# A change to a kernel

A Trainium2 kernel in raw Bass for eight cores. Each change is traced through the code before it is run; then its result is given, and at the end why.

## The inputs

From the reference program:

~~~python
kernel_name = 'mk_seq_preln_d1_jaxref_r8_61cbba'
_drawn_inputs = setup_inputs
def setup_inputs(seed: int=0):
    np.random.seed(seed)
    _w = jnp.asarray
    def _L0_attn_setup():
        import jax, jax.numpy as jnp
        import numpy as np
        B, S, D = (4, 256, 128)
        H, K = (16, 64)
        EPS = 0.001
        key = jax.random.key(seed)
        ks = jax.random.split(key, 11)
        s = 0.02
        return {'x': jax.random.normal(ks[0], (B, S, D), jnp.float32), 'Wq': jax.random.normal(ks[1], (D, H, K), jnp.float32) * s, 'bq': jnp.zeros((H, K), jnp.float32), 'Wk': jax.random.normal(ks[2], (D, H, K), jnp.float32) * s, 'bk': jnp.zeros((H, K), jnp.float32), 'Wv': jax.random.normal(ks[3], (D, H, K), jnp.float32) * s, 'bv': jnp.zeros((H, K), jnp.float32), 'Wo': jax.random.normal(ks[4], (H, K, D), jnp.float32) * s, 'bo': jnp.zeros((D,), jnp.float32), 'gamma': jnp.ones((D,), jnp.float32), 'beta': jnp.zeros((D,), jnp.float32)}
    _L0_attn_in = _L0_attn_setup()
    def _L0_ffn_setup():
        import jax, jax.numpy as jnp
        import numpy as np
        B, S, D = (4, 256, 128)
        EXP = 4
        H = EXP * D
        E = 8
        TOP_K = 2
        key = jax.random.key(seed)
        ks = jax.random.split(key, 8)
        scale1 = 1.0 / np.sqrt(D)
        scale2 = 1.0 / np.sqrt(H)
        x = jax.random.normal(ks[0], (B, S, D), dtype=jnp.float32)
        W1 = jax.random.uniform(ks[1], (E, D, H), jnp.float32, -scale1, scale1)
        b1 = jax.random.uniform(ks[2], (E, H), jnp.float32, -scale1, scale1)
        W2 = jax.random.uniform(ks[3], (E, H, D), jnp.float32, -scale2, scale2)
        b2 = jax.random.uniform(ks[4], (E, D), jnp.float32, -scale2, scale2)
        Wr = jax.random.uniform(ks[5], (D, E), jnp.float32, -scale1, scale1)
        br = jax.random.uniform(ks[6], (E,), jnp.float32, -scale1, scale1)
        return {'input_emb': x, 'W1': W1, 'b1': b1, 'W2': W2, 'b2': b2, 'Wr': Wr, 'br': br}
    _L0_ffn_in = _L0_ffn_setup()
    _d = {'L0_attn_x': _L0_attn_in['x'], 'L0_attn_Wq': _L0_attn_in['Wq'], 'L0_attn_bq': _L0_attn_in['bq'], 'L0_attn_Wk': _L0_attn_in['Wk'], 'L0_attn_bk': _L0_attn_in['bk'], 'L0_attn_Wv': _L0_attn_in['Wv'], 'L0_attn_bv': _L0_attn_in['bv'], 'L0_attn_Wo': _L0_attn_in['Wo'], 'L0_attn_bo': _L0_attn_in['bo'], 'L0_attn_gamma': _L0_attn_in['gamma'], 'L0_attn_beta': _L0_attn_in['beta'], 'L0_ffn_W1': _L0_ffn_in['W1'], 'L0_ffn_b1': _L0_ffn_in['b1'], 'L0_ffn_W2': _L0_ffn_in['W2'], 'L0_ffn_b2': _L0_ffn_in['b2'], 'L0_ffn_Wr': _L0_ffn_in['Wr'], 'L0_ffn_br': _L0_ffn_in['br']}
    _x0 = _d['L0_attn_x']
    _d['L0_attn_x'] = jax.random.normal(jax.random.fold_in(jax.random.key(seed), 1), (4, 1024, 128), dtype=_x0.dtype)
    del _x0
    return _d
def setup_inputs(seed=0):
    import zlib
    import numpy as np
    out = dict(_drawn_inputs(seed))
    spreads = {'L0_attn_bq': (0.0, 0.8),
     'L0_attn_bk': (0.0, 0.8),
     'L0_attn_bv': (0.0, 0.1),
     'L0_attn_bo': (0.0, 0.1),
     'L0_attn_gamma': (1.0, 0.2),
     'L0_attn_beta': (0.0, 0.1)}
    factors = {'L0_attn_Wq': 8.0,
     'L0_attn_Wk': 8.0,
     'L0_attn_Wv': 8.0,
     'L0_ffn_b1': 7.641,
     'L0_ffn_b2': 6.454}
    for name, (base, spread) in spreads.items():
        noise = np.random.default_rng([zlib.crc32(name.encode()), seed]).standard_normal(out[name].shape)
        drawn = base * np.exp(spread * noise) if base else spread * noise
        out[name] = jnp.asarray(drawn.astype(out[name].dtype))
    for name, factor in factors.items():
        out[name] = (out[name] * factor).astype(out[name].dtype)
    return out
~~~

## The kernel

This version passes the check below. Parts that the changes do not touch are left out, as marked.

~~~python
from contextlib import ExitStack
import numpy as np
import concourse.bass as bass
from concourse import mybir
ALU = mybir.AluOpType
ACT = mybir.ActivationFunctionType
AX = mybir.AxisListType
F32 = mybir.dt.float32
F16 = mybir.dt.float16
BF16 = mybir.dt.bfloat16
P = 128
CORES = 8
HEADS, HEAD = 16, 64
HK = HEADS * HEAD
EXPERTS, HIDDEN = 8, 512
PAIRS = HEADS // 2
KEYS, QUERIES = 1024, 512
KT, QT = KEYS // P, QUERIES // P
HALF = QUERIES // 2
HT = HALF // P
FC = HIDDEN // P
UNITS = EXPERTS * FC
ATTN_EPS, LN_EPS = 1e-3, 1e-5
SCALE = HEAD ** -0.5
HEADROOM = 8.0
# ... lines 26 to 28 left out
COLS = DUP0 + 4
G0, BETA0, BO0, BR0 = 0, P, 2 * P, 3 * P
ROWS = BR0 + EXPERTS
WF = 2 * P
SLOTS_STAGE = 4
LATE = 9
STEPS = 8
TOTAL = PAIRS * STEPS
LAG = 3
RING = 4
STACKS = 3
SPLIT = PAIRS - 2
def step_parts(g):
    p, s = divmod(g, STEPS)
    if p < SPLIT:
        return p, s // 4, range(2 * (s % 4), 2 * (s % 4) + 2), 0, QUERIES
    half, r = divmod(g - SPLIT * STEPS, STEPS)
    return SPLIT + r // 4, r // 2 % 2, range(4 * (r % 2), 4 * (r % 2) + 4), half * HALF, HALF
def closes(g):
    return step_parts(g)[2][-1] == KT - 1
CLOSING = [g for g in range(TOTAL) if closes(g)]
CLOSED = {(step_parts(g)[0], step_parts(g)[3] // HALF): n + 1 for n, g in enumerate(CLOSING)}
CLOSE_BANK = [6] * (2 * SPLIT) + [6, 5] * 3 + [6, 4]
FIRST_USE = {}
# ... lines 53 to 56 left out
FIRST = [(0, "k0"), (0, "q"), (0, "k1"), (1, "k0"), (1, "k1"), (1, "q"), (0, "v0")]
FIRST_BANK = [2, 3, 6, 7, 2, 3, 6]
BY_BANK6 = (0, "v1")
BY_POOL = FIRST[2:]
def through_bank7(g):
    p, s = divmod(g, STEPS)
    if p == 0:
        return [("proj", 2, "k0"), ("proj", 0, "v1"), ("rows", 0, 1), ("proj", 2, "k1"), ("proj", 2, "q"),
                ("proj", 1, "v0"), ("rows", 1, 0), ("proj", 1, "v1")][s]
    if p < SPLIT:
        return [("proj", p + 2, "k0"), ("rows", p, 1), ("proj", p + 2, "k1"), ("proj", p + 2, "q"),
                ("ctx", p - 1, 0), ("rows", p + 1, 0), ("proj", p + 1, "v0"), ("proj", p + 1, "v1")][s]
    return {0: ("rows", SPLIT, 1), 2: ("rows", SPLIT + 1, 0), 3: ("proj", SPLIT + 1, "v0"),
            4: ("proj", SPLIT + 1, "v1"), 5: ("rows", SPLIT + 1, 1), 6: ("ctx", SPLIT - 1, 0),
            8: ("ctx", SPLIT, 0), 11: CTX_BEHIND, 16: ("ctx", SPLIT, 1)}.get(g - SPLIT * STEPS)
CTX_BEHIND, LAST_USE = ("ctx", PAIRS - 1, 0), ("ctx", PAIRS - 1, 1)
PROJ = list(FIRST)
USES = [("proj",) + FIRST[3], ("rows", 0, 0)]
for _g in range(TOTAL + LAG):
    _u = through_bank7(_g)
    if _u:
        if _u[1:] != BY_BANK6:
            USES.append(_u)
        if _u[0] == "proj":
            PROJ.append(_u[1:])
USES.append(LAST_USE)
PROJ_AT = {what: i for i, what in enumerate(PROJ)}
LOW_AT = {what: i for i, what in enumerate(what for what in PROJ if what not in BY_POOL)}
ROWS_AT = {what[1:]: i for i, what in enumerate(u for u in USES if u[0] == "rows")}
CTX_AT = {what[1:]: i for i, what in enumerate(u for u in USES if u[0] == "ctx")}
FIRST_MAX, NATURAL_MAX = 8, 6
NATURAL = set(range(NATURAL_MAX)) | set(range(8, 12))
MAX_DONE = [8, 8, 9, 10, 12, 14, 15, 16]
MAX_FASTER = 44
def max_tiles(g):
    def done(i):
        if i < 0:
            return FIRST_MAX
        return MAX_DONE[i] if i < STEPS else min(i + 9 + max(0, min(i - MAX_FASTER, 4)), 8 * PAIRS)
    return range(done(g - 1), done(g))
UNIT, UNIT_BEFORE = {}, {}
_last = {}
def _take(use, unit):
    UNIT[use], UNIT_BEFORE[use] = unit, _last.get(unit)
    _last[unit] = use
for _m in range(FIRST_MAX):
    _take(("max", _m), 2 if _m % 2 == 0 else 0)
for _g in range(TOTAL):
    _units = (0, 2, 1) if any(max_tiles(i) for i in range(_g, TOTAL)) else (0, 1)
    for _u in [("scores", _g)] + [("max", m) for m in max_tiles(_g)]:
        _take(_u, min(_units, key=lambda unit: list(UNIT).index(_last[unit]) if unit in _last else -1))
def scores_first(g):
    return g == 1
def close_first(g):
    return g >= TOTAL - 4
def low_by_vector(g):
    return (STEPS <= g < MAX_FASTER and g % 4 == 3) or g in (53, 55, 56, 58, 60, 61, 63)
def lows_done(g, by_vector):
    return sum(1 for i in range(g + 1) if low_by_vector(i) == by_vector)
LOADS_BEHIND_ROWS = {STEPS - 2: (1, 2), 2 * STEPS - 3: (3, 4), 3 * STEPS - 3: (5, 6), 4 * STEPS - 3: (7, 8)}
LATE_STEP = {min(4 + 6 * i, 50): i for i in range(LATE)}
WARM = 20
WARM_BETWEEN = 3, 2
HLAG = 6
HBUF = 8
SLOTS = 2 * UNITS
LOGITS, LOGITS_SHIFTED, LOGITS_EXP, ROUTING = (2, 29), (3, 30), (4, 32), (6, 34)
ROUTING_REST, ROUTING_T, B2_TERM = (8, 35), (14, UNITS + 14), (16, UNITS + 16)
CONTEXT_LEFT, PAIR_BEFORE_LAST = {2: TOTAL - 2, 3: TOTAL - 1}, 4
LAST_CTX, LAST_OUT, NORM_B, RESIDUAL_B, NORMALISE_B, X2_B = 5, 8, 11, 17, 22, 25
X2_BANK = (3, 7)
HIGH_A, LOW_B, HIGH_C = 0, 32, 64
STACK_ROWS = HIGH_C + EXPERTS
ROUTING_STACK = HLAG + FC, 36
def hidden_low_by_vector(u):
    return u % 4 == 3
def hidden_lows(u, by_vector):
    return sum(1 for i in range(u + 1) if hidden_low_by_vector(i) == by_vector)
def build_program():
    nc = bass.Bass("TRN2", target_bir_lowering=False)
    dram = {}
    for name, shape in (("x", [P, KT, P]), ("w_first", [P, 3, WF]), ("w_rest", [P, 3, HK - WF]),
                        ("cols", [P, COLS]), ("rows", [1, ROWS]), ("wr", [P, EXPERTS]),
                        ("b2", [EXPERTS, P]), ("late", [LATE, P, HK])):
        dram[name] = nc.dram_tensor(name, shape, F32, kind="ExternalInput").ap()
    out = nc.dram_tensor("out", [P, QT, P], F32, kind="ExternalOutput").ap()
    stack = ExitStack()
    with stack:
        def sb(name, shape, dt):
            return stack.enter_context(nc.sbuf_tensor(name, shape, dt))
        def sem(name):
            return stack.enter_context(nc.semaphore(name))
        psum = stack.enter_context(nc.psum_tensor("psum", [P, 8, 512], F32))
        ident, ident16 = sb("ident", [P, P], F32), sb("ident16", [P, P], F16)
        xb = sb("xb", [P, KT, P], F32)
        xn = sb("xn", [P, KT, P], F32)
        xT_hi, xT_lo = sb("xT_hi", [P, KEYS], F16), sb("xT_lo", [P, KEYS], F16)
        cols = sb("cols_sb", [P, COLS], F32)
        rows = sb("rows_sb", [P, ROWS], F32)
        wr_sb, b2_sb = sb("wr_sb", [P, EXPERTS], F32), sb("b2_sb", [STACK_ROWS, P], F32)
        b2_stack = sb("b2_stack", [STACK_ROWS, P], F16)
        neg_half = sb("neg_half", [P, KT], F32)
# ... lines 159 to 171 left out
        rden = sb("rden", [P, 2, QT], F32)
        ctx = sb("ctx", [P, 2, QT, P], F32)
        cT_hi, cT_lo = sb("cT_hi", [P, PAIRS, QUERIES], F16), sb("cT_lo", [P, PAIRS, QUERIES], F16)
        y = sb("y", [P, QT, P], F32)
        st2, mv2 = sb("st2", [P, QT, 6], F32), sb("mv2", [P, 2, QT, 2], F32)
# ... lines 177 to 179 left out
        x2_hi, x2_lo = sb("x2_hi", [P, QUERIES], F16), sb("x2_lo", [P, QUERIES], F16)
        lg, lg2, ex, rest, wsel, rt = (sb(n, [P, QT, EXPERTS], F32)
                                       for n in ("lg", "lg2", "ex", "rest", "wsel", "rt"))
        top, rs = sb("top", [P, QT, 8], F32), sb("rs", [P, 2, QT], F32)
        rt_stack, rT = sb("rt_stack", [P, QT, STACK_ROWS], F16), sb("rT", [STACK_ROWS, QUERIES], F16)
        h32, h_lo = sb("h32", [P, HBUF, HALF], F32), sb("h_lo", [P, HBUF, HALF], F16)
        def high_half(ap):
            return ap.bitcast(BF16).rearrange("p (n two) -> p n two", two=2)[:, :, 1]
        s_x = [sem(f"x_loaded{i}") for i in range(2)]
        s_w0, s_w0r = sem("pair0_kq_weights_loaded"), sem("other_first_weights_loaded")
        s_table = sem("act_table_used")
        s_w1 = [sem(f"rest_of_{n}_weights_loaded") for n in "kqv"]
        s_cols, s_small = sem("bias_cols_loaded"), sem("small_loaded")
        s_late = [sem(f"late_loaded{i}") for i in range(SLOTS_STAGE)]
        s_ident16, s_b2_clear, s_b2_high, s_b2_low = (sem(n) for n in ("ident16_ready", "b2_cleared", "b2_hi_ready",
                                                                       "b2_lo_ready"))
        s_stack_clear, s_rt_high, s_rt_stack = (sem(n) for n in ("routing_stack_cleared", "routing_hi_ready",
                                                                 "routing_stack_ready"))
        s_ident0, s_ident, s_half = sem("ident_cleared"), sem("ident_ready"), sem("neg_half_ready")
        s_ones, s_one = sem("ones_rows_ready"), sem("ones_columns_ready")
        s_var, s_rstd = sem("ln1_variance"), sem("ln1_rstd")
        s_xn = sem("ln1_tile_done")
        s_xT, s_xTh, s_xTl = sem("xT_in_psum"), sem("xT_hi_ready"), sem("xT_lo_ready")
        s_w0h, s_w0l = sem("w0_hi_ready"), sem("w0_lo_ready")
        s_wh, s_whp, s_wl = sem("w_hi_ready"), sem("w_hi_by_gpsimd"), sem("w_lo_ready")
        s_lwh, s_lwl = sem("late_hi_ready"), sem("late_lo_ready")
        s_bo, s_beta = sem("bo_added"), sem("beta_added")
        s_pj, s_phi, s_plo = sem("projected"), sem("projection_hi"), sem("projection_lo")
        s_c32, s_plp = sem("projection_float32"), sem("projection_lo_by_gpsimd")
        s_kq = [sem(f"stacks_placed{b}") for b in range(STACKS)]
        s_lo1 = [sem(f"second_stacks_placed{b}") for b in range(STACKS)]
# ... lines 211 to 216 left out
        s_ct, s_cth, s_ctl = sem("ctx_transposed"), sem("ctx_T_hi"), sem("ctx_T_lo")
        s_wo, s_y = sem("attn_out_ready"), sem("attn_out_read")
        s_v2, s_r2, s_z = sem("ln_variance"), sem("ln_rstd"), sem("gamma_term_done")
        s_x1, s_x2 = sem("x1_ready"), sem("x2_ready")
# ... lines 221 to 225 left out
        s_hlp, s_hlv = sem("hidden_lo_by_gpsimd"), sem("hidden_lo_by_vector")
        s_w2, s_cb = sem("unit_multiplied"), sem("expert_added")
        s_out = [sem(f"out_stored{a}") for a in range(2)]
        s_ch = sem("vector_chain")
        def low_done(what):
            if what in BY_POOL:
                return s_plp, BY_POOL.index(what) + 1
            return s_plo, LOW_AT[what] + 1
        def projection_read(what):
            if what == (0, "k1"):
                return s_c32, 1
            return (s_phi, PROJ_AT[what] + 1) if what in BY_POOL else low_done(what)
        def unit_free(use):
            before = UNIT_BEFORE[use]
            return (s_exp, before[1] + 1) if before[0] == "scores" else (s_red, before[1] + 1)
        def unit_banks(use):
            return psum[:, 2 * UNIT[use]:2 * UNIT[use] + 2, :]
        def chunk32(k):
            return probs[:, 1 + k % 6 // 2, k % 2 * 512:(k % 2 + 1) * 512]
        def bank7_free(use):
            before = USES[USES.index(use) - 1]
            if before[0] == "proj":
                return projection_read(before[1:])
            if before[0] == "rows":
                return s_mr, ROWS_AT[before[1:]] + 1
            return s_ctl, CTX_AT[before[1:]] + 1
        def placed_before(pair):
            return pair // STACKS + 1
        def stacks_placed(pair):
            return s_kq[pair % STACKS], 16 * 8 * placed_before(pair)
        def second_stacks_placed(pair):
            return s_lo1[pair % STACKS], 16 * 2 * placed_before(pair)
        def proj_bank(i):
            if PROJ[i] == BY_BANK6:
                return 6
            return FIRST_BANK[i] if i < len(FIRST) else 7
        WHICH = {"k": 0, "q": 1, "v": 2}
        def ctx_queries(pair, half):
            return slice(0, QUERIES) if pair < SPLIT else slice(HALF * half, HALF * (half + 1))
        FIRST_PART = [(slice(0, 2), slice(P, WF)), (2, slice(0, WF))]
        def pair_bias(pair, piece):
            c = (BQ0 if piece[0] == "q" else BK0) + pair
            return cols[:, c:c + 1]
        def sync_program(sp):
            for i in range(2):
                sp.dma_start(xb[:, QT * i:QT * (i + 1), :], dram["x"][:, QT * i:QT * (i + 1), :]).then_inc(s_x[i], 16)
            sp.dma_start(stage[:, 0:2, 0:P], dram["w_first"][:, 0:2, 0:P]).then_inc(s_w0, 16)
            sp.dma_start(cols[:], dram["cols"]).then_inc(s_cols, 16)
            sp.dma_start(stage[:, 0:2, P:WF], dram["w_first"][:, 0:2, P:WF]).then_inc(s_w0r, 16)
            sp.dma_start(stage[:, 2, 0:WF], dram["w_first"][:, 2, :]).then_inc(s_w0r, 16)
            for n in range(3):
                sp.dma_start(stage[:, n, WF:HK], dram["w_rest"][:, n, :]).then_inc(s_w1[n], 16)
            def load_late(i):
                sp.dma_start(stage[:, (3 + i) % SLOTS_STAGE, :], dram["late"][i]).then_inc(s_late[(3 + i) % SLOTS_STAGE], 16)
            load_late(0)
            sp.dma_start(rows[:], dram["rows"].to_broadcast([P, ROWS])).then_inc(s_small, 16)
            sp.dma_start(wr_sb[:], dram["wr"]).then_inc(s_small, 16)
            sp.wait_ge(s_b2_clear, 1)
            for r in (HIGH_A, LOW_B, HIGH_C):
                sp.dma_start(b2_sb[r:r + EXPERTS, :], dram["b2"]).then_inc(s_small, 16)
            def place_k_high(pair):
                b = pair % STACKS
                sp.wait_ge(s_phi, PROJ_AT[pair, "k1"] + 1)
                for h in range(2):
                    r = slice(h * HEAD, (h + 1) * HEAD)
                    sp.dma_start(k_stack[0:HEAD, b, h, :], k_nat[r, pair % 2, 0, :]).then_inc(s_kq[b], 16)
                    sp.dma_start(k_stack[HEAD:P, b, h, :], k_nat[r, pair % 2, 0, :]).then_inc(s_kq[b], 16)
            def place_k_low(pair):
                b = pair % STACKS
                if pair == 0:
                    sp.wait_ge(*low_done((0, "k0")))
                sp.wait_ge(*low_done((pair, "k1")))
                for h in range(2):
                    sp.dma_start(k_one[0:HEAD, b, h, :],
                                 k_nat[h * HEAD:(h + 1) * HEAD, pair % 2, 1, :]).then_inc(s_lo1[b], 16)
            def place_q_high(pair):
                b = pair % STACKS
                sp.wait_ge(s_phi, PROJ_AT[pair, "q"] + 1)
                for h in range(2):
                    high = q_nat[h * HEAD:(h + 1) * HEAD, pair % 2, 0, :].unsqueeze(1).to_broadcast([HEAD, 2, QUERIES])
                    sp.dma_start(q_both[0:HEAD, b, h, :, :], high).then_inc(s_kq[b], 16)
            def place_q_low(pair):
                b = pair % STACKS
                sp.wait_ge(*low_done((pair, "q")))
                for h in range(2):
                    sp.dma_start(q_stack[HEAD:P, b, h, :],
                                 q_nat[h * HEAD:(h + 1) * HEAD, pair % 2, 1, :]).then_inc(s_kq[b], 16)
# ... lines 313 to 320 left out
            for g in range(TOTAL):
                use = through_bank7(g)
                if use and use[0] == "proj":
                    if use[2] == "k1":
                        if use[1] >= STACKS:
                            sp.wait_ge(s_S, STEPS * (use[1] - STACKS + 1))
                        place_k_high(use[1])
                        place_k_low(use[1])
                    if use[2] == "q" and use[1] >= 2:
                        place_q_high(use[1])
                        place_q_low(use[1])
                if g in LOADS_BEHIND_ROWS:
                    sp.wait_ge(s_row[0], 16 * (use[1] + 1))
                    for i in LOADS_BEHIND_ROWS[g]:
                        if i < SLOTS_STAGE:
                            sp.wait_ge(s_wl, i + 2)
                        else:
                            sp.wait_ge(s_lwl, i - SLOTS_STAGE + 1)
                        load_late(i)
            for a in range(2):
                sp.wait_ge(s_cb, EXPERTS * (a + 1))
                sp.dma_start(out[:, HT * a:HT * (a + 1), :], xb[:, HT * a:HT * (a + 1), :]).then_inc(s_out[a], 16)
            for a in range(2):
                sp.wait_ge(s_out[a], 16)
        def project(pe, what):
            i = PROJ_AT[what]
            pair, piece = what
            bank = proj_bank(i)
            hp = slice(pair * P, (pair + 1) * P)
            n = WHICH[piece[0]]
            wh, wl = w_hi[:, n, hp], w_lo[:, n, hp]
            if piece[0] == "v":
                for t in range(4):
                    c = slice((4 * int(piece[1]) + t) * P, (4 * int(piece[1]) + t + 1) * P)
                    o = psum[:, bank, t * P:(t + 1) * P]
                    pe.matmul(o, xT_hi[:, c], wh, start=True, stop=False)
                    pe.matmul(o, xT_hi[:, c], wl, start=False, stop=False)
                    ins = pe.matmul(o, xT_lo[:, c], wh, start=False, stop=True)
            else:
                c = slice(512, 1024) if piece[:2] == "k1" else slice(0, 512)
                pe.matmul(psum[:, bank, :], wh, xT_hi[:, c], start=True, stop=False)
                if what == (0, "k0"):
                    pe.wait_ge(s_w0l, 1)
                pe.matmul(psum[:, bank, :], wl, xT_hi[:, c], start=False, stop=False)
                if what in ((0, "k0"), (0, "k1")):
                    pe.wait_ge(s_xTl, 1 + int(piece[1]))
                ins = pe.matmul(psum[:, bank, :], wh, xT_lo[:, c], start=False, stop=True)
            ins.then_inc(s_pj, 1)
        def tensor_program(pe):
            pe.wait_ge(s_ident, 1)
            def keep_warm(n):
                for i in range(n):
                    pe.matmul(psum[:, 5, 0:P], ident[:], ident[:], start=True, stop=True)
# ... lines 374 to 380 left out
            def max_tile(m):
# ... lines 382 to 390 left out
                if UNIT_BEFORE["max", m]:
                    pe.wait_ge(*unit_free(("max", m)))
                for i in range(2):
                    ins = pe.matmul(unit_banks(("max", m))[:, i, :], q[:, t * P:(t + 1) * P],
                                    k[:, i * 512:(i + 1) * 512], start=True, stop=True)
                ins.then_inc(s_mx, 1)
            def rows_of_max(pair, h):
                pe.wait_ge(s_red, 8 * pair + 4 * h + 4)
                pe.wait_ge(*bank7_free(("rows", pair, h)))
                pe.transpose(psum[0:QT, 7, 0:P], mcol[:, pair % 2, h, :], ident[:]).then_inc(s_mt, 1)
            def transpose_ctx(pair, half, use):
                pe.wait_ge(s_ctx, CLOSED[pair, half])
                pe.wait_ge(*bank7_free(use))
                for t in range(QT) if pair < SPLIT else range(HT * half, HT * (half + 1)):
                    ins = pe.transpose(psum[:, 7, t * P:(t + 1) * P], ctx[:, pair % 2, t, :], ident[:])
                ins.then_inc(s_ct, 1)
# ... lines 407 to 430 left out
            def third_unit_free(pe):
                pe.wait_ge(s_red, 8 * PAIRS)
                pe.wait_ge(s_exp, 1 + max(g for g in range(TOTAL) if UNIT["scores", g] == 2))
            def context(g):
                pair, h, keys, q0, nq = step_parts(g)
                n = sum(1 for c in CLOSING if c < g)
                bank = CLOSE_BANK[n]
                if keys[0] == 0:
                    if bank == 4:
                        pe.wait_ge(s_y, 1)
                    elif bank in CLOSE_BANK[:n]:
                        pe.wait_ge(s_ctx, 1 + max(i for i in range(n) if CLOSE_BANK[i] == bank))
                    elif bank == 5:
                        third_unit_free(pe)
# ... lines 445 to 450 left out
                if low_by_vector(g):
                    pe.wait_ge(s_lod, lows_done(g, True))
                else:
                    pe.wait_ge(s_lop, lows_done(g, False))
                for i, kt in enumerate(keys):
                    v = v_ext[:, pair % 2, kt, h, :]
# ... lines 457 to 467 left out
            def attn_out(a, pairs):
                if pairs[0] == 0:
# ... lines 470 to 472 left out
                    else:
                        pe.wait_ge(s_ctx, 1 + max(n for n in range(len(CLOSING)) if CLOSE_BANK[n] == 5))
                pe.wait_ge(s_ctl, CTX_AT[pairs[-1], a if pairs[-1] >= SPLIT else 0] + 1)
                for p in pairs:
                    wh, wl = late_hi[:, 0, p * P:(p + 1) * P], late_lo[:, 0, p * P:(p + 1) * P]
# ... lines 478 to 486 left out
            def transpose_x2(a):
                pe.wait_ge(s_x2, a + 1)
                if a == 0:
                    pe.wait_ge(s_exp, TOTAL)
                else:
                    pe.wait_ge(s_ctl, len(CTX_AT))
                for t in range(HT):
                    ins = pe.transpose(psum[:, X2_BANK[a], t * P:(t + 1) * P], x2[:, HT * a + t, :], ident[:])
                ins.then_inc(s_x2t, 1)
            def first_projection(i):
                if i == 0:
                    pe.wait_ge(s_xTh, 1)
                if i == 2:
                    pe.wait_ge(s_xTh, 2)
                if FIRST[i] in ((1, "k0"), (0, "v0")):
                    pe.wait_ge(s_wl, 1 if FIRST[i][0] == 1 else 2)
                if FIRST_BANK[i] in FIRST_BANK[:i]:
                    before = max(j for j in range(i) if FIRST_BANK[j] == FIRST_BANK[i])
                    pe.wait_ge(*projection_read(FIRST[before]))
                project(pe, FIRST[i])
# ... lines 507 to 552 left out
            def logits(a):
                pe.wait_ge(s_x2f, a + 1)
                if a == 0:
                    pe.wait_ge(s_ctx, len(CLOSING) - 1)
                else:
                    pe.wait_ge(s_acc, 1)
                for t in range(HT):
                    c = slice((HT * a + t) * P, (HT * a + t + 1) * P)
                    ins = pe.matmul(psum[:, 6, t * EXPERTS:(t + 1) * EXPERTS], x2T[:, c], wr_sb[:],
                                    start=True, stop=True)
                ins.then_inc(s_lg, 1)
            def transpose_routing(a):
                pe.wait_ge(s_rt_stack, a + 1)
                pe.wait_ge(s_ident16, 1)
                for t in range(HT):
                    ins = pe.transpose(psum[0:STACK_ROWS, 6, t * P // 2:(t + 1) * P // 2].bitcast(F16),
                                       rt_stack[:, HT * a + t, :], ident16[:])
                ins.then_inc(s_rtt, 1)
            def b2_term(a):
                pe.wait_ge(s_rts, a + 1)
                pe.wait_ge(s_b2_low, 1)
                for t in range(HT):
                    ins = pe.matmul(psum[:, 6, t * P:(t + 1) * P], rT[:, (HT * a + t) * P:(HT * a + t + 1) * P],
                                    b2_stack[:], start=True, stop=True)
                ins.then_inc(s_b2, 1)
            def first_product(u):
# ... lines 579 to 584 left out
                if u >= 3:
                    pe.wait_ge(s_h32, u - 2)
                e, c = divmod(s, FC)
                w = slice(e % 2 * HIDDEN + c * P, e % 2 * HIDDEN + (c + 1) * P)
                wh, wl = late_hi[:, 1 + e // 2, w], late_lo[:, 1 + e // 2, w]
                q = slice(a * HALF, (a + 1) * HALF)
                o = psum[:, u % 3, 0:HALF]
                pe.matmul(o, wh, x2_hi[:, q], start=True, stop=False)
                pe.matmul(o, wl, x2_hi[:, q], start=False, stop=False)
                if s == 0:
                    pe.wait_ge(s_x2l, a + 1)
                pe.matmul(o, wh, x2_lo[:, q], start=False, stop=True).then_inc(s_h, 1)
            def second_product(u):
                a, s = divmod(u, UNITS)
                ge, c = divmod(u, FC)
                if c == 0 and ge >= 2:
                    pe.wait_ge(s_cb, ge - 1)
                if u == 0:
                    pe.wait_ge(s_ctx, len(CLOSING))
                    pe.wait_ge(s_x2f, 1)
                if hidden_low_by_vector(u):
                    pe.wait_ge(s_hlv, hidden_lows(u, True))
                else:
                    pe.wait_ge(s_hlp, hidden_lows(u, False))
                w = slice(s % 8 * P, (s % 8 + 1) * P)
                wh, wl = late_hi[:, 5 + s // 8, w], late_lo[:, 5 + s // 8, w]
                hh = high_half(h32[:, u % HBUF, :])
                for t in range(HT):
                    o = psum[:, 3 + ge % 2, t * P:(t + 1) * P]
                    r = slice(t * P, (t + 1) * P)
                    pe.matmul(o, hh[:, r], wh, start=(c == 0 and t == 0), stop=False, skip_group_check=True)
                    pe.matmul(o, hh[:, r], wl, start=False, stop=False, skip_group_check=True)
                    ins = pe.matmul(o, h_lo[:, u % HBUF, r], wh, start=False, stop=(c == FC - 1),
                                    skip_group_check=True)
                ins.then_inc(s_w2, 1)
            for u in range(SLOTS + HLAG):
                if u < SLOTS:
                    first_product(u)
                if u == LOGITS[0]:
                    logits(0)
                if u in CONTEXT_LEFT:
                    context(CONTEXT_LEFT[u])
                if u == PAIR_BEFORE_LAST:
                    attn_out(1, [SPLIT])
                if u == LAST_CTX:
                    transpose_ctx(*LAST_USE[1:], LAST_USE)
                if u == LAST_OUT:
                    attn_out(1, [PAIRS - 1])
                if u == X2_B:
                    transpose_x2(1)
                if u == LOGITS[1]:
# ... lines 636 to 642 left out
        def scalar_program(act):
            act.wait_ge(s_half, 1)
            nc.scalar.activation(rt[:, 0, :], neg_half[:], ACT.Copy).then_inc(s_table, 1)
            def first_weights_high(part):
                n, c = FIRST_PART[part]
                act.wait_ge(s_w0r, 32)
                nc.scalar.activation(w_hi[:, n, c], stage[:, n, c], ACT.Copy).then_inc(s_wh, 1)
            def x_high(i):
                act.wait_ge(s_xT, i + 1)
                nc.scalar.activation(xT_hi[:, i * 512:(i + 1) * 512], psum[:, i, :], ACT.Copy).then_inc(s_xTh, 1)
            def projection_high(what):
# ... lines 654 to 670 left out
                if piece[0] == "v":
                    c = int(piece[1])
                    if pair >= 2:
                        last = max(g for g in range(TOTAL) if step_parts(g)[0] == pair - 2)
                        act.wait_ge(s_pv, last + 1)
                    nc.scalar.activation(v_ext[:, pair % 2, 4 * c:4 * c + 4, :, 0:HEAD],
                                         src.rearrange("p (t h k) -> p t h k", t=4, h=2), ACT.Copy).then_inc(s_phi, 1)
# ... lines 678 to 690 left out
            def rows_of_max(pair, h):
                i = ROWS_AT[pair, h]
                act.wait_ge(s_mt, i + 1)
                if pair >= 2:
                    act.wait_ge(s_row[h], 16 * (pair - 1))
                nc.scalar.activation(mrow[:, pair % 2, h, :], psum[0:QT, 7, 0:P], ACT.Copy,
                                     bias=HEADROOM / SCALE, scale=-1.0).then_inc(s_mr, 1)
                act.wait_ge(s_mr, i + 1)
                act.dma_start(q_max[HEAD:HEAD + 1, pair % STACKS, h, :], mrow[:, pair % 2, h, :]).then_inc(s_row[h], 16)
            def ctx_high(pair, half):
                q = ctx_queries(pair, half)
                act.wait_ge(s_ct, CTX_AT[pair, half] + 1)
                nc.scalar.activation(cT_hi[:, pair, q], psum[:, 7, q], ACT.Identity,
                                     bias=cols[:, BV0 + pair:BV0 + pair + 1]).then_inc(s_cth, 1)
# ... lines 705 to 715 left out
            def read_bank7(use):
                if use and use[0] == "proj":
                    projection_high(use[1:])
                elif use and use[0] == "rows":
                    rows_of_max(use[1], use[2])
                elif use and use[0] == "ctx":
                    ctx_high(use[1], use[2])
            for g in range(TOTAL):
# ... lines 724 to 729 left out
                elif g > 0:
                    act.wait_ge(s_plp, min(2 * g, len(BY_POOL)))
                nc.scalar.activation(probs[:, g % RING, :],
                                     unit_banks(("scores", g)).rearrange("p a b -> p (a b)"),
# ... lines 734 to 740 left out
            def x2_high(a):
                act.wait_ge(s_x2t, a + 1)
                q = slice(a * HALF, (a + 1) * HALF)
                nc.scalar.activation(x2_hi[:, q], psum[:, X2_BANK[a], 0:HALF], ACT.Copy).then_inc(s_x2h, 1)
            def x2_full(a):
                q = slice(a * HALF, (a + 1) * HALF)
                act.wait_ge(s_x2l, a + 1)
                nc.scalar.activation(x2T[:, q], psum[:, X2_BANK[a], 0:HALF], ACT.Copy).then_inc(s_x2f, 1)
            def logits_exp(a):
                act.wait_ge(s_lgr, a + 1)
                tt = slice(HT * a, HT * (a + 1))
                nc.scalar.activation(ex[:, tt, :], lg2[:, tt, :], ACT.Exp).then_inc(s_le, 1)
            def routing_copy(a):
                act.wait_ge(s_rtt, a + 1)
                nc.scalar.activation(rT[:, a * HALF:(a + 1) * HALF], psum[0:STACK_ROWS, 6, 0:HALF // 2].bitcast(F16),
                                     ACT.Copy).then_inc(s_rts, 1)
            x2_high(0)
            ctx_high(SPLIT, 1)
            x2_full(0)
            for u in range(SLOTS):
                act.wait_ge(s_h, u + 1)
                if u >= HBUF:
                    act.wait_ge(s_w2, u - HBUF + 1)
                s = u % UNITS
                nc.scalar.activation(h32[:, u % HBUF, :], psum[:, u % 3, 0:HALF], ACT.Relu,
                                     bias=cols[:, B10 + s:B10 + s + 1]).then_inc(s_h32, 1)
                if u == LOGITS_EXP[0]:
                    logits_exp(0)
                if u == LAST_CTX:
                    ctx_high(*LAST_USE[1:])
                if u == X2_B:
                    x2_high(1)
                    x2_full(1)
                if u == LOGITS_EXP[1]:
                    logits_exp(1)
                if u in ROUTING_T:
                    routing_copy(u // UNITS)
        def gpsimd_program(pool):
            nc.gpsimd.memset(ident[:], 0.0).then_inc(s_ident0, 1)
            nc.gpsimd.memset(neg_half[:], -0.5).then_inc(s_half, 1)
            pool.wait_ge(s_ident0, 1)
            nc.gpsimd.affine_select(out=ident[:], in_=ident[:], compare_op=ALU.not_equal, fill=1.0, base=0,
                                    pattern=[[-1, P]], channel_multiplier=1).then_inc(s_ident, 1)
            pool.wait_ge(s_half, 1)
            pool.wait_ge(s_ident, 1)
# ... lines 786 to 790 left out
            def first_root(i):
                pool.wait_ge(s_var, i + 1)
                tt = slice(QT * i, QT * (i + 1))
                nc.gpsimd.tensor_tensor(rstd[:, tt], var_eps[:, tt], neg_half[:, tt], ALU.pow).then_inc(s_rstd, 1)
            def weights_high(n):
                pool.wait_ge(s_w1[n], 16)
                nc.gpsimd.tensor_copy(w_hi[:, n, WF:HK], stage[:, n, WF:HK]).then_inc(s_whp, 1)
            def first_weights_low(part):
                n, c = FIRST_PART[part]
                pool.wait_ge(s_wh, part + 1)
                nc.gpsimd.tensor_tensor(w_lo[:, n, c], stage[:, n, c], w_hi[:, n, c], ALU.subtract).then_inc(s_wl, 1)
            def weights_low(n):
                c = slice(WF, HK)
                pool.wait_ge(s_whp, 1 + n)
                nc.gpsimd.tensor_tensor(w_lo[:, n, c], stage[:, n, c], w_hi[:, n, c], ALU.subtract).then_inc(s_wl, 1)
# ... lines 806 to 849 left out
            def root(a, which):
                pool.wait_ge(s_v2, 2 * a + which + 1)
                tt = slice(HT * a, HT * (a + 1))
                nc.gpsimd.tensor_tensor(rstd2[:, which, tt], var_eps2[:, which, tt], neg_half[:, tt],
                                        ALU.pow).then_inc(s_r2, 1)
# ... lines 855 to 883 left out
        def vector_program(dve):
            links = [0]
            def link(ins):
                links[0] += 1
                ins.then_inc(s_ch, 1)
                dve.wait_ge(s_ch, links[0])
            def variance(tiles, st_, mv_, ve, eps):
                for t in tiles:
                    ins = nc.vector.bn_aggr(mv_[:, t, :], st_[:, t, :])
                link(ins)
                tt = slice(tiles[0], tiles[-1] + 1)
                return nc.vector.tensor_scalar(ve[:, tt], mv_[:, tt, 1], eps, None, ALU.add)
# ... lines 896 to 898 left out
            def statistics(i):
                tiles = range(QT * i, QT * (i + 1))
                dve.wait_ge(s_x[i], 16)
                for t in tiles:
                    ins = nc.vector.bn_stats(st[:, t, :], xb[:, t, :])
                link(ins)
                variance(tiles, st, mv, var_eps, LN_EPS).then_inc(s_var, 1)
            def normalise(i):
                dve.wait_ge(s_rstd, i + 1)
                for t in range(QT * i, QT * (i + 1)):
                    nc.vector.tensor_scalar(xn[:, t, :], xb[:, t, :], mv[:, t, 0:1], rstd[:, t:t + 1],
                                            ALU.subtract, ALU.mult).then_inc(s_xn, 1)
            def x_low(i):
                dve.wait_ge(s_xTh, i + 1)
                c = slice(i * 512, (i + 1) * 512)
                nc.vector.tensor_tensor(xT_lo[:, c], psum[:, i, :], xT_hi[:, c], ALU.subtract).then_inc(s_xTl, 1)
# ... lines 915 to 933 left out
            def reduce_tile(m):
                pair, h, t = m // 8, m // 4 % 2, m % 4
                dve.wait_ge(s_mx, m + 1)
                if t == 0 and pair >= 2:
                    dve.wait_ge(s_mt, ROWS_AT[pair - 2, h] + 1)
                nc.vector.reduce_max(mcol[:, pair % 2, h, t:t + 1], unit_banks(("max", m)), AX.XY).then_inc(s_red, 1)
            def ctx_low(pair, half):
                q = ctx_queries(pair, half)
                dve.wait_ge(s_cth, CTX_AT[pair, half] + 1)
                nc.vector.scalar_tensor_tensor(cT_lo[:, pair, q], psum[:, 7, q], cols[:, BV0 + pair:BV0 + pair + 1],
                                               cT_hi[:, pair, q], ALU.add, ALU.subtract).then_inc(s_ctl, 1)
# ... lines 945 to 958 left out
            def probs_low(g):
                dve.wait_ge(s_exp, g + 1)
                p = probs[:, g % RING, :]
                nc.vector.tensor_tensor(probs_lo[:, g % RING, :], p, high_half(p), ALU.subtract).then_inc(s_lod, 1)
# ... lines 963 to 996 left out
            def attn_norm(a):
# ... lines 998 to 1000 left out
                nc.vector.tensor_tensor(y[:, tt, :], psum[:, 4 + a, 0:HALF].rearrange("p (t d) -> p t d", t=HT),
                                        xn[:, tt, :], ALU.add).then_inc(s_y, 1)
                dve.wait_ge(s_y, a + 1)
                for t in range(HT * a, HT * (a + 1)):
                    ins = nc.vector.bn_stats(st2[:, t, :], y[:, t, :])
# ... lines 1006 to 1025 left out
            def normalise2(a):
                dve.wait_ge(s_r2, 2 * a + 2)
                for t in range(HT * a, HT * (a + 1)):
                    ins = nc.vector.tensor_scalar(x2[:, t, :], xb[:, t, :], mv2[:, 1, t, 0:1], rstd2[:, 1, t:t + 1],
                                                  ALU.subtract, ALU.mult)
                ins.then_inc(s_x2, 1)
            def x2_low(a):
                dve.wait_ge(s_x2h, a + 1)
                q = slice(a * HALF, (a + 1) * HALF)
                nc.vector.tensor_tensor(x2_lo[:, q], psum[:, X2_BANK[a], 0:HALF], x2_hi[:, q],
                                        ALU.subtract).then_inc(s_x2l, 1)
            def shift_logits(a):
                tt = slice(HT * a, HT * (a + 1))
                dve.wait_ge(s_lg, a + 1)
                link(nc.vector.tensor_tensor(lg[:, tt, :],
                                             psum[:, 6, 0:HT * EXPERTS].rearrange("p (t e) -> p t e", t=HT),
                                             rows[:, BR0:BR0 + EXPERTS].unsqueeze(1).to_broadcast([P, HT, EXPERTS]),
                                             ALU.add))
                link(nc.vector.reduce_max(rs[:, 0, tt], lg[:, tt, :], AX.X))
                nc.vector.tensor_tensor(lg2[:, tt, :], lg[:, tt, :],
                                        rs[:, 0, tt].unsqueeze(2).to_broadcast([P, HT, EXPERTS]),
                                        ALU.subtract).then_inc(s_lgr, 1)
            def routing(a):
                tiles = range(HT * a, HT * (a + 1))
                dve.wait_ge(s_le, a + 1)
                for t in tiles:
                    ins = nc.vector.max(top[:, t, :], ex[:, t, :])
                link(ins)
# ... lines 1054 to 1067 left out
            def routing_stack(a):
                tt = slice(HT * a, HT * (a + 1))
                dve.wait_ge(s_stack_clear, 1)
                dve.wait_ge(s_rt, a + 1)
                high = rt_stack[:, tt, HIGH_A:HIGH_A + EXPERTS]
                nc.vector.tensor_copy(rt_stack[:, tt, HIGH_C:HIGH_C + EXPERTS], rt[:, tt, :])
                nc.vector.tensor_copy(high, rt[:, tt, :]).then_inc(s_rt_high, 1)
                dve.wait_ge(s_rt_high, a + 1)
                nc.vector.tensor_tensor(rt_stack[:, tt, LOW_B:LOW_B + EXPERTS], rt[:, tt, :], high,
                                        ALU.subtract).then_inc(s_rt_stack, 1)
            def add_b2(a):
                tt = slice(HT * a, HT * (a + 1))
                dve.wait_ge(s_b2, a + 1)
                dve.wait_ge(s_cb, EXPERTS * a + 2)
                nc.vector.tensor_tensor(xb[:, tt, :], psum[:, 6, 0:HALF].rearrange("p (t d) -> p t d", t=HT),
                                        xb[:, tt, :], ALU.add).then_inc(s_acc, 1)
            def add_expert(ge):
                a, e = divmod(ge, EXPERTS)
                dve.wait_ge(s_w2, FC * (ge + 1))
                if ge > 0:
                    dve.wait_ge(s_cb, ge)
                if e == 0:
                    dve.wait_ge(s_rt, a + 1)
                if e == 2:
                    dve.wait_ge(s_acc, a + 1)
                for t in range(HT):
                    q = HT * a + t
                    ins = nc.vector.scalar_tensor_tensor(xb[:, q, :], psum[:, 3 + ge % 2, t * P:(t + 1) * P],
                                                         rt[:, q, e:e + 1], xb[:, q, :], ALU.mult, ALU.add)
                ins.then_inc(s_cb, 1)
            def hidden_low(u):
                dve.wait_ge(s_h32, u + 1)
                h = h32[:, u % HBUF, :]
                nc.vector.tensor_tensor(h_lo[:, u % HBUF, :], h, high_half(h), ALU.subtract).then_inc(s_hlv, 1)
            for g in range(TOTAL):
                attention_step(g)
                if g == TOTAL - 5:
                    attn_norm(0)
                if g == TOTAL - 3:
                    residual(0)
            x2_low(0)
            close_context(TOTAL - LAG)
            ctx_low(SPLIT, 1)
            probs_low(TOTAL - 1)
            for u in range(SLOTS + HLAG + 1):
                if u >= 1 and u - 1 < SLOTS and hidden_low_by_vector(u - 1):
                    hidden_low(u - 1)
                if u >= HLAG + FC and (u - HLAG) % FC == 0:
                    add_expert((u - HLAG) // FC - 1)
                if u in ROUTING_STACK:
                    routing_stack(u // UNITS)
                if u == LOGITS_SHIFTED[0]:
                    shift_logits(0)
                if u - 1 in CONTEXT_LEFT and closes(CONTEXT_LEFT[u - 1]):
                    close_context(CONTEXT_LEFT[u - 1])
                if u == LAST_CTX + 1:
# ... lines 1124 to 1146 left out
            def _(sp):
                sync_program(sp)
            @block.scalar
            def _(act):
                scalar_program(act)
            @block.gpsimd
            def _(pool):
                gpsimd_program(pool)
            @block.tensor
            def _(pe):
                tensor_program(pe)
            @block.vector
            def _(dve):
                vector_program(dve)
    return nc
def kernel(L0_attn_x, L0_attn_Wq, L0_attn_bq, L0_attn_Wk, L0_attn_bk, L0_attn_Wv, L0_attn_bv, L0_attn_Wo,
# ... lines 1163 to 1165 left out
    def columns(b):
        return np.asarray(b).reshape(-1, P).T
# ... lines 1168 to 1171 left out
    twice = [np.tile(np.asarray(b)[h], 2)[:, None] for b in (L0_attn_bk, L0_attn_bq) for h in range(2)]
# ... lines 1173 to 1189 left out
~~~

## The check

Each version is built for the chip and then run in the instruction-level simulator with its race detector on. The run must end, and the outputs must be finite and agree with the reference within bounds. A version can fail by a data race, a semaphore race, a deadlock, NaN or inf, wrong values, a read of memory that it has not written, or a refusal by the build. The simulator fills memory that was never written with NaN and refuses most reads of bytes that still belong to an earlier tile. The race detector takes semaphore waits and drains, with what follows from them, as order. Queue order serves between TensorE's matmuls and transposes, except in the row-tile case below; on another engine it does not order a compute instruction's write after an earlier compute instruction's read, whatever the distance. It also counts as data races, when nothing orders them, two engines on one PSUM bank and 32-partition quadrant, reads included; two matmuls from different row tiles of one tiling mode into one bank and quadrant; and two Pool instructions in which different Q7 cores both read or both write the same 16 partitions, the cores being counted from each operand's start partition. A wait on an engine's compute instruction covers its earlier compute instructions. Most reads of SBUF or PSUM bytes last written under another tensor's name are refused, padding included.

## Change 1, to the kernel above

~~~diff
--- before.py
+++ after.py
@@ -68,7 +68,7 @@
                 ("ctx", p - 1, 0), ("rows", p + 1, 0), ("proj", p + 1, "v0"), ("proj", p + 1, "v1")][s]
     return {0: ("rows", SPLIT, 1), 2: ("rows", SPLIT + 1, 0), 3: ("proj", SPLIT + 1, "v0"),
             4: ("proj", SPLIT + 1, "v1"), 5: ("rows", SPLIT + 1, 1), 6: ("ctx", SPLIT - 1, 0),
-            8: ("ctx", SPLIT, 0), 11: CTX_BEHIND, 16: ("ctx", SPLIT, 1)}.get(g - SPLIT * STEPS)
+            9: ("ctx", SPLIT, 0), 11: CTX_BEHIND, 16: ("ctx", SPLIT, 1)}.get(g - SPLIT * STEPS)
 CTX_BEHIND, LAST_USE = ("ctx", PAIRS - 1, 0), ("ctx", PAIRS - 1, 1)
 PROJ = list(FIRST)
 USES = [("proj",) + FIRST[3], ("rows", 0, 0)]
@@ -92,7 +92,7 @@
     def done(i):
         if i < 0:
             return FIRST_MAX
-        return MAX_DONE[i] if i < STEPS else min(i + 9 + max(0, min(i - MAX_FASTER, 4)), 8 * PAIRS)
+        return MAX_DONE[i] if i < STEPS else min(i + 9 + max(0, min(i - MAX_FASTER + 1, 5)), 8 * PAIRS)
     return range(done(g - 1), done(g))
 UNIT, UNIT_BEFORE = {}, {}
 _last = {}
@@ -129,7 +129,9 @@
 STACK_ROWS = HIGH_C + EXPERTS
 ROUTING_STACK = HLAG + FC, 36
 def hidden_low_by_vector(u):
-    return u % 4 == 3
+    return u % 4 == 3 and u not in (11, 15)
+def expert_bank(ge, t):
+    return 5 if ge == 2 * EXPERTS - 1 and t == HT - 1 else 3 + ge % 2
 def hidden_lows(u, by_vector):
     return sum(1 for i in range(u + 1) if hidden_low_by_vector(i) == by_vector)
 def build_program():
@@ -195,6 +197,7 @@
                                                                        "b2_lo_ready"))
         s_stack_clear, s_rt_high, s_rt_stack = (sem(n) for n in ("routing_stack_cleared", "routing_hi_ready",
                                                                  "routing_stack_ready"))
+        s_w2_first, s_last = sem("last_product_first_tile"), sem("last_expert_added")
         s_ident0, s_ident, s_half = sem("ident_cleared"), sem("ident_ready"), sem("neg_half_ready")
         s_ones, s_one = sem("ones_rows_ready"), sem("ones_columns_ready")
         s_var, s_rstd = sem("ln1_variance"), sem("ln1_rstd")
@@ -269,6 +272,7 @@
         def sync_program(sp):
             for i in range(2):
                 sp.dma_start(xb[:, QT * i:QT * (i + 1), :], dram["x"][:, QT * i:QT * (i + 1), :]).then_inc(s_x[i], 16)
+            sp.wait_ge(s_x[0], 16)
             sp.dma_start(stage[:, 0:2, 0:P], dram["w_first"][:, 0:2, 0:P]).then_inc(s_w0, 16)
             sp.dma_start(cols[:], dram["cols"]).then_inc(s_cols, 16)
             sp.dma_start(stage[:, 0:2, P:WF], dram["w_first"][:, 0:2, P:WF]).then_inc(s_w0r, 16)
@@ -338,7 +342,10 @@
                             sp.wait_ge(s_lwl, i - SLOTS_STAGE + 1)
                         load_late(i)
             for a in range(2):
-                sp.wait_ge(s_cb, EXPERTS * (a + 1))
+                if a == 0:
+                    sp.wait_ge(s_cb, EXPERTS)
+                else:
+                    sp.wait_ge(s_last, HT)
                 sp.dma_start(out[:, HT * a:HT * (a + 1), :], xb[:, HT * a:HT * (a + 1), :]).then_inc(s_out[a], 16)
             for a in range(2):
                 sp.wait_ge(s_out[a], 16)
@@ -609,13 +616,18 @@
                 w = slice(s % 8 * P, (s % 8 + 1) * P)
                 wh, wl = late_hi[:, 5 + s // 8, w], late_lo[:, 5 + s // 8, w]
                 hh = high_half(h32[:, u % HBUF, :])
+                last = ge == 2 * EXPERTS - 1
+                if last:
+                    pe.wait_ge(s_y, 2)
                 for t in range(HT):
-                    o = psum[:, 3 + ge % 2, t * P:(t + 1) * P]
+                    o = psum[:, expert_bank(ge, t), t * P:(t + 1) * P]
                     r = slice(t * P, (t + 1) * P)
-                    pe.matmul(o, hh[:, r], wh, start=(c == 0 and t == 0), stop=False, skip_group_check=True)
+                    pe.matmul(o, hh[:, r], wh, start=(c == 0 and (t == 0 or last)), stop=False, skip_group_check=True)
                     pe.matmul(o, hh[:, r], wl, start=False, stop=False, skip_group_check=True)
                     ins = pe.matmul(o, h_lo[:, u % HBUF, r], wh, start=False, stop=(c == FC - 1),
                                     skip_group_check=True)
+                    if u == SLOTS - 1 and t == 0:
+                        ins.then_inc(s_w2_first, 1)
                 ins.then_inc(s_w2, 1)
             for u in range(SLOTS + HLAG):
                 if u < SLOTS:
@@ -770,6 +782,7 @@
                     ctx_high(*LAST_USE[1:])
                 if u == X2_B:
                     x2_high(1)
+                if u == X2_B + 1:
                     x2_full(1)
                 if u == LOGITS_EXP[1]:
                     logits_exp(1)
@@ -1083,7 +1096,9 @@
                                         xb[:, tt, :], ALU.add).then_inc(s_acc, 1)
             def add_expert(ge):
                 a, e = divmod(ge, EXPERTS)
-                dve.wait_ge(s_w2, FC * (ge + 1))
+                last = ge == 2 * EXPERTS - 1
+                if not last:
+                    dve.wait_ge(s_w2, FC * (ge + 1))
                 if ge > 0:
                     dve.wait_ge(s_cb, ge)
                 if e == 0:
@@ -1092,9 +1107,14 @@
                     dve.wait_ge(s_acc, a + 1)
                 for t in range(HT):
                     q = HT * a + t
-                    ins = nc.vector.scalar_tensor_tensor(xb[:, q, :], psum[:, 3 + ge % 2, t * P:(t + 1) * P],
+                    if last:
+                        dve.wait_ge(*((s_w2_first, 1) if t == 0 else (s_w2, FC * (ge + 1))))
+                    ins = nc.vector.scalar_tensor_tensor(xb[:, q, :], psum[:, expert_bank(ge, t), t * P:(t + 1) * P],
                                                          rt[:, q, e:e + 1], xb[:, q, :], ALU.mult, ALU.add)
-                ins.then_inc(s_cb, 1)
+                    if last:
+                        ins.then_inc(s_last, 1)
+                if not last:
+                    ins.then_inc(s_cb, 1)
             def hidden_low(u):
                 dve.wait_ge(s_h32, u + 1)
                 h = h32[:, u % HBUF, :]
~~~

### Trace

1. The hunks, in order.
 - `through_bank7`: `("ctx", SPLIT, 0)` moves from offset 8 to 9, so g = 57 instead of 56 (SPLIT = 6, STEPS = 8). Touches bank 7, `s_ct`, `s_cth`, `s_ctl`.
 - `max_tiles`: the added term becomes `min(i - MAX_FASTER + 1, 5)`. Changes the step of late max tiles and the tables `UNIT`, `UNIT_BEFORE`.
 - `hidden_low_by_vector`: u = 11 and 15 leave the vector engine. Touches `h_lo`, `s_hlv`, `s_hlp`.
 - `expert_bank`: for ge = 15, t = 1, bank 5.
 - New semaphores `s_w2_first`, `s_last`.
 - `sync_program`: a wait on `s_x[0]`; the second store waits on `s_last`.
 - `second_product`: new bank, new `start`, wait on `s_y`, extra increment.
 - `scalar_program`: `x2_full(1)` at u = 26.
 - `add_expert`: split waits, `s_last` in place of the last `s_cb`.

2. Does moving the context transpose reorder bank 7? Offsets are now 0, 2, 3, 4, 5, 6, 9, 11, 16; the sequence of uses is the same, so `USES`, `CTX_AT` and `bank7_free` keep their values. The transpose waits `CLOSED[6, 0]`: twelve closings belong to pairs 0 to 5, then g = 49 and g = 51, so the value is 14. Closing 51 long precedes g = 57 if context lags by LAG = 3.

3. Can the `ctx` buffer be overwritten before the later transpose? Pair 6, half 0 uses tiles `range(0, 2)` of slot 0; half 1 of the same pair uses tiles 2 and 3 according to `range(HT * half, HT * (half + 1))`, and no pair 8 exists. Slot 0 tiles 0 and 1 stay untouched in principle; the writer `close_context` is left out.

4. Could `attn_out(0, ...)` be issued on TensorE before the moved transpose, and so wait on `s_ctl` for ever? Its call sites lie in the left-out lines 507 to 552. What shows is `attn_norm(0)` at g = 59 after `attention_step(59)`, and `ctx(7, 0)` at 59, so output for half 0 must end at 59 or later anyway. A call for pair 6 between 56 and 57 is not printed, and nothing printed shows a cycle. This remains open.

5. The max tiles by hand. `done(43)` = 52; then 44: 54, 45: 56, 46: 58, 47: 60, 48: 62, 49: 63, 50: 64. Formerly 53, 55, 57, 59, 61, 62, 63, and 64 at 51. All 64 tiles are still covered once, no range runs backwards, and no step has more than two.

6. Are the operands of earlier tiles there? Pair 7 begins with m = 56 at step 46, as before (old `done(46)` = 57 also included it). Its projections are `("proj", p + 2, ...)` for p = 5 at g = 40, 42, 43. `reduce_tile(60)`, for the max tile that TensorE issues in step 48, waits `s_mt` for rows(5, 1), issued at g = 41. `rows_of_max(7, 0)` at g = 50 needs `s_red` 60, with tile 59 now issued at step 47; `rows_of_max(7, 1)` at g = 53 needs 64, issued by 50. All demands come after their supplies.

7. Does the new unit allotment leave a unit reused without order? `_take` records the predecessor and `unit_free` derives the wait from it, so the chain is recomputed with the table. From g = 51 scores use units 0 and 1; `third_unit_free` computes its `s_exp` value as a maximum over the table and waits `s_red` 64. The first closing in bank 5 is the one at g = 51, whose first step is 50, and that goes through `third_unit_free`. Two max tiles in step 44 is the shape of old steps 45 to 48, with three units taken in turn. The order inside a step is in left-out lines.

8. Do the counts of hidden lows agree? For u = 11 the product takes the else branch: `hidden_lows(11, False)` = 10 (all of 0 to 11 but 3 and 7); for u = 15 it is 14. The vector loop calls `hidden_low(u - 1)` only under the predicate, so `s_hlv` at u = 19 is 3 (3, 7, 19). The GpSimd loop is left out; it must take the complement by the same function, since the PE's count does.

9. Is `h_lo[:, 3]` safe when its writer changes between u = 3, 11 and 19? `s_h32` reaches u + 1 only after ScalarE waited `s_w2 >= u - 7`, and that product had itself waited on the previous low part. For u = 11, `s_w2 >= 4` covers product 3, ordering both the vector's write and TensorE's read before a GpSimd write behind `s_h32`. SBUF operands are legal on GpSimd.

10. Does the wait on `s_x[0]` stall sync? Both x loads are issued on the lines before it, and nothing in them depends on a later load. Only one DMA increments that semaphore, to 16.

11. The last product: ge = 15, u = 60 to 63. Tile 0 goes to bank 4 (3 + 15 % 2), tile 1 to bank 5 columns 128 to 255. The Trainium skill (PSUM page) states that `first_mm` clears the bits of the whole bank. At u = 60, `start` is true for both tiles, each the first in its own bank; at 61 to 63 it is false, so both sums accumulate over four chunks.

12. Is either bank still in use? Bank 4 held ge = 13; `wait_ge(s_cb, 14)` at c = 0 covers its reader. Bank 5 held the attention output of a = 1, read by `psum[:, 4 + a, 0:HALF]` with `then_inc(s_y, 1)`; the new `pe.wait_ge(s_y, 2)` covers that. No later printed user of bank 5 appears, and `attn_norm(1)` is due near u = 11, so value 2 arrives.

13. Does VectorE meet TensorE in a bank? `add_expert(15)` tile 0 waits `s_w2_first` 1, raised by the last matmul of tile 0 at u = 63; later matmuls write bank 5 only. Tile 1 waits `s_w2` 64, raised by the last matmul of all. The two increments sit on different instructions, since HT = 2. `add_expert(14)` reads bank 3, which ge = 15 never touches.

14. Who still needs `s_cb` 16? It now stops at 15. TensorE asks at most ge - 1 = 14, `add_b2(1)` asks 10, `add_expert(15)` asks 15, and the store now asks `s_last` 2, which two vector instructions give. Those write `xb` tiles 2 and 3, exactly the stored slice, after `s_cb` 15.

15. Does delaying `x2_full(1)` close a cycle? At u = 26 ScalarE first needs `s_h` 27 and `s_w2` 19; product 18 issues at PE step 24. `first_product(26)` follows `transpose_x2(1)`, needing only `s_h32` 24 and x2 from VectorE. `logits(1)` at u = 29 is the printed reader awaiting `s_x2f` 2. ScalarE's u = 26 activation does not need it. Bank 7 is still read by `x2_full` after `s_x2l` 2, so it cannot meet `x2_low(1)`.

16. Weighing: no fault follows from printed lines. The riskiest new access is the tile 1 product in bank 5, closed by `pe.wait_ge(s_y, 2)` and by `start` on its first matmul. The residual doubt is the unprinted place of `attn_out(0, ...)` relative to g = 57, and the left-out GpSimd loop. The forecast is that the version passes; should it fail, a deadlock is the likeliest form.

Verdict before the run: it passes the check (chance of passing: 82 in 100).

### Result

The version passed the check. It also gave the right result on a Trainium2 chip.

## Why change 1 passed

A near version failed with a data race:

~~~text
PsumBankConflict: PSUM bank conflict (core 0): DVE READ(psum) and the earlier PE WRITE(psum) both use PSUM bank 4, partitions 0-31, and nothing orders them: the earlier instruction is PE instruction #3017 and engine DVE is only synchronized with PE instructions through #3014.
Prior Instruction I-4749 :  PE Matmult out=[dt.float32@psum_set+2176:[[4096, 128], [1, 128]]] in=[dt.float16@late_hi_set+9088:[[9216, 128], [1, 128]], dt.float16@h_lo_set+1920:[[2048, 128], [1, 128]]] start_tensor_calc=False stop_tensor_calc=True tile_size=(128, 128) tile_position=(0, 0)  update:S[unit_multiplied]++1
[cut]
~~~

From that version to this one:

~~~diff
--- before.py
+++ after.py
@@ -131,4 +131,6 @@
 def hidden_low_by_vector(u):
     return u % 4 == 3 and u not in (11, 15)
+def expert_bank(ge, t):
+    return 5 if ge == 2 * EXPERTS - 1 and t == HT - 1 else 3 + ge % 2
 def hidden_lows(u, by_vector):
     return sum(1 for i in range(u + 1) if hidden_low_by_vector(i) == by_vector)
@@ -615,8 +617,11 @@
                 wh, wl = late_hi[:, 5 + s // 8, w], late_lo[:, 5 + s // 8, w]
                 hh = high_half(h32[:, u % HBUF, :])
+                last = ge == 2 * EXPERTS - 1
+                if last:
+                    pe.wait_ge(s_y, 2)
                 for t in range(HT):
-                    o = psum[:, 3 + ge % 2, t * P:(t + 1) * P]
+                    o = psum[:, expert_bank(ge, t), t * P:(t + 1) * P]
                     r = slice(t * P, (t + 1) * P)
-                    pe.matmul(o, hh[:, r], wh, start=(c == 0 and t == 0), stop=False, skip_group_check=True)
+                    pe.matmul(o, hh[:, r], wh, start=(c == 0 and (t == 0 or last)), stop=False, skip_group_check=True)
                     pe.matmul(o, hh[:, r], wl, start=False, stop=False, skip_group_check=True)
                     ins = pe.matmul(o, h_lo[:, u % HBUF, r], wh, start=False, stop=(c == FC - 1),
@@ -1105,5 +1110,5 @@
                     if last:
                         dve.wait_ge(*((s_w2_first, 1) if t == 0 else (s_w2, FC * (ge + 1))))
-                    ins = nc.vector.scalar_tensor_tensor(xb[:, q, :], psum[:, 3 + ge % 2, t * P:(t + 1) * P],
+                    ins = nc.vector.scalar_tensor_tensor(xb[:, q, :], psum[:, expert_bank(ge, t), t * P:(t + 1) * P],
                                                          rt[:, q, e:e + 1], xb[:, q, :], ALU.mult, ALU.add)
                     if last:
~~~

The place most likely to break is the split drain of the last expert. `add_expert(15)` now reads tile 0 after `s_w2_first` 1, while TensorE still has tile 1's three matmuls of u = 63 to do.

The near version kept both tiles in bank 3 + 15 % 2 = 4. Its message names the PE write at `psum_set+2176`, which is 4 * 512 + 128: bank 4, tile 1, with the `unit_multiplied` increment. That is #3017. DVE is ordered only through #3014, three matmuls earlier, the last of tile 0. Only `s_w2_first` is raised on that matmul, so the DVE read is tile 0's early one, the only read between that wait and the wait for `s_w2` 64. Columns differ, but the check counts two engines in one bank and quadrant, and the Trainium skill's PSUM page says a different address there still collides on the chip.

Here `return 5 if ge == 2 * EXPERTS - 1 and t == HT - 1 else 3 + ge % 2` puts tile 1 in bank 5, so the early read of bank 4 meets no later write. Both `second_product` and `add_expert` use `expert_bank`. Bank 5's earlier reader, `attn_norm(1)`, is covered by `pe.wait_ge(s_y, 2)`; `start=(c == 0 and (t == 0 or last))` opens the sum in the new bank at u = 60. Tile 1's read waits for `s_w2` 64.

The trace in hindsight. The forecast was right, and for the right cause. Step 13 decided it: after `s_w2_first`, "later matmuls write bank 5 only", so the early read of bank 4 is alone; steps 11 and 12 cover the opening and the earlier use of bank 5.

Step 15 is false in "needing only `s_h32` 24 and x2 from VectorE": `transpose_x2(1)` also has `pe.wait_ge(s_ctl, len(CTX_AT))`. It does not change the outcome.

Steps 4 and 8 rested on left-out lines, the call sites of `attn_out(0, ...)` and the GpSimd loop, and steps 3 and 7 partly did. The pass shows that no deadlock or race arose there in the simulator. The chip run gave the right result.

To carry over. When a PSUM drain is split so that one tile is read while TensorE still writes another, check that the two tiles lie in different banks or different 32-partition quadrants, since disjoint columns of one bank and quadrant still collide. Then check that the new bank's last reader is waited for and that its first matmul has `start`.
